# Causal cross-attention, then tree-routed feed-forward attention, with residuals over eight batches

A Trainium2 kernel in raw Bass, and a series of changes to it. Each change is traced through the code, then its result is given.

The kernel runs two blocks over eight batches, each with a prologue ("before"), a loop of seven trips ("batch") and a final pass ("last"). The first block computes multi-head attention with row maxima and stores its sum with the input to `x1_dram`; the second loads that, evaluates three branches of leaf-routed layers, attends among them and adds the residual. PE multiplies and transposes into PSUM rings: `ps_d` with two slots, `ps_a` with three. ACT writes the high part of each split result or the exponentials, DVE writes the low part, maxima and output sums, Pool does residual copies and masks, and SP issues the DMAs. Each ring slot is handed on by a running count, such as `d_full` and `d_done`, that `Order.count` computes from a key's place in its list of uses.

## The inputs

The reference program's inputs, by name, type and shape:

~~~text
x: float32 [8, 512, 256]
ctx_1024: float32 [8, 512, 256]
L0_xattn_Wq: float32 [256, 256]
L0_xattn_Wkv: float32 [256, 512]
L0_xattn_Wout: float32 [256, 256]
L0_xattn_bout: float32 [256]
L0_ffn_q_node_w: float32 [15, 256]
L0_ffn_q_node_b: float32 [15]
L0_ffn_q_w1: float32 [16, 256, 64]
L0_ffn_q_b1: float32 [16, 64]
L0_ffn_q_w2: float32 [16, 64, 256]
L0_ffn_q_b2: float32 [16, 256]
L0_ffn_k_node_w: float32 [15, 256]
L0_ffn_k_node_b: float32 [15]
L0_ffn_k_w1: float32 [16, 256, 64]
L0_ffn_k_b1: float32 [16, 64]
L0_ffn_k_w2: float32 [16, 64, 256]
L0_ffn_k_b2: float32 [16, 256]
L0_ffn_v_node_w: float32 [15, 256]
L0_ffn_v_node_b: float32 [15]
L0_ffn_v_w1: float32 [16, 256, 64]
L0_ffn_v_b1: float32 [16, 64]
L0_ffn_v_w2: float32 [16, 64, 256]
L0_ffn_v_b2: float32 [16, 256]
~~~

## The kernel

This version passes the check below. Parts that the changes do not touch are left out, as marked.

~~~python
from contextlib import ExitStack
import concourse.bass as bass
from concourse import mybir
F32 = mybir.dt.float32
F32R = mybir.dt.float32r
BF16 = mybir.dt.bfloat16
ALU = mybir.AluOpType
ACT = mybir.ActivationFunctionType
AX = mybir.AxisListType
P = 128
B, N, D = 8, 512, 256
H = 16
DH = D // H
HG = 4
G = H // HG
T = N // P
KC = D // P
J = 2 * N
JT = J // P
LEAVES, LEAF_W, NODES = 16, 64, 15
BR = 3
HID = LEAVES * LEAF_W
HT = HID // P
PARTS = 3
PAIRS = ((0, 0), (0, 1), (1, 0), (1, 1), (0, 2), (2, 0))
SK = len(PAIRS) * DH
VW = DH + 1
BIG = 1e30
EPS = 1e-5
SCALE1 = float(DH) ** -0.5
SCALE2 = float(D) ** -0.5
UNITS = G * JT
STILES = H * T
LEAD = 26
S_PER_UNIT = (2, 2, 2, 2, 2, 2, 2, 1)
TAIL = STILES - G * sum(S_PER_UNIT)
STACK = 2 * len(PAIRS)
M_AT = 4
FRONT = [("xT",), ("cT",), ("q",), ("k", 0), ("k", 1), ("v", 0), ("v", 1)]
FRONT_AT = {10: ("xT",), 11: ("cT",), 13: ("q",), 14: ("k", 0), 16: ("k", 1)}
STATS_AT, NORM_AT = 6, 9
def row_tiles(n, count, more):
    tiles = [divmod(m, STILES) for m in range(n, n + count)]
    return [(k, m) for k, m in tiles if k == 0 or more]
def unit_tiles(u, more):
    return row_tiles(LEAD + sum(S_PER_UNIT) * (u // JT) + sum(S_PER_UNIT[:u % JT]), S_PER_UNIT[u % JT], more)
def tail_tiles(part):
    return row_tiles(STILES + LEAD - TAIL + TAIL // 2 * part, TAIL // 2, True)
def uses_d(more):
    keys = []
    for u in range(UNITS):
        keys += [("s",) + n for n in unit_tiles(u, more)]
        if u % JT == 1 and u > JT:
            keys += [("oT", u // JT - 1)]
        if more and u in FRONT_AT:
            keys += [FRONT_AT[u]]
    if not more:
        return keys + [("oT", G - 1), ("dT",), ("out", 0), ("out", 1)]
    return (keys + [("v", 0), ("oT", G - 1), ("v", 1)] + [("s",) + n for n in tail_tiles(0)] + [("dT",)]
            + [("s",) + n for n in tail_tiles(1)] + [("out", 0), ("out", 1)])
def uses_a(more):
    keys = []
    for u in range(UNITS):
        if u + 1 < UNITS or more:
            keys += [("e", (u + 1) % UNITS, h) for h in range(HG)]
        if u % JT == M_AT and (u // JT + 1 < G or more):
            keys += [("m", (u // JT + 1) % G)]
    return keys
def chain_steps(where):
    def mx(n):
        return [("mx", n[0], n[1] // (HG * T))] if n[1] % (HG * T) == HG * T - 1 else []
# ... lines 72 to 92 left out
class Order:
    def __init__(self, before, batch, last):
# ... lines 95 to 98 left out
        for where, keys in (("before", before), ("batch", batch), ("last", last)):
            assert len(self.number[where]) == len(keys), where
    def count(self, at, key):
        return at[1] * self.per + self.number[at[0]][key] + 1
class Ring(Order):
    def __init__(self, slots, *uses):
        super().__init__(*uses)
        self.slots = slots
        assert self.per % slots == 0, self.per
    def slot(self, at, key):
        return self.number[at[0]][key] % self.slots
    def wait_free(self, engine, at, key, emptied, source=None):
        number = self.number[at[0]]
        if source is not None and number[source] > number[key] - self.slots:
            engine.wait_ge(emptied, self.count(at, source))
        elif number[key] >= self.slots:
            engine.wait_ge(emptied, self.count(at, key) - self.slots)
RING_D = Ring(2, FRONT + [("s", 0, n) for n in range(LEAD)], uses_d(True), uses_d(False))
RING_A = Ring(3, [("m", 0)] + [("e", 0, h) for h in range(HG)], uses_a(True), uses_a(False))
CHAIN = Order(*(chain_steps(where) for where in ("before", "batch", "last")))
def uses_f(more):
    return ([("f", 0), ("f", 1)] + ([("yT",)] if more else []) + [("f", 2)] + ([("node",)] if more else [])
            + [("pT", 0), ("pT", 1), ("y",)])
USES_H = [("one", r) for r in range(BR)] + [("h", r, t) for r in range(BR) for t in range(HT)]
RING_H = Ring(3, [], USES_H, USES_H)
RING_F = Ring(2, [("yT",), ("node",)], uses_f(True), uses_f(False))
HIGH_F = Order(*([key for key in uses if key[0] not in ("node", "y")]
# ... lines 126 to 130 left out
def program(nc, x, ctx, wq, wkv, wout, bout, ffn, c_ident, c_mask, c_path, c_flip, out):
    keep = ExitStack()
    with keep:
        def sem(name):
            return keep.enter_context(nc.semaphore(name))
        def sb(name, shape, dt=F32):
            return keep.enter_context(nc.sbuf_tensor(name, shape, dt))
        x1_dram = nc.dram_tensor("x1_dram", (B, N, D), F32, kind="Internal").ap()
# ... lines 139 to 154 left out
        ps_d = keep.enter_context(nc.psum_tensor("ps_d", [P, 2, 1024], F32))
        ps_a = keep.enter_context(nc.psum_tensor("ps_a", [P, 3, 512], F32))
        ps_o = keep.enter_context(nc.psum_tensor("ps_o", [P, 512], F32))
# ... lines 158 to 166 left out
        raw_zeroed, pool_setup, dve_setup = sem("raw_zeroed"), sem("pool_setup"), sem("dve_setup")
        w_high, w_split = sem("w_high"), sem("w_split")
        bias_split, bias_rows = sem("bias_split"), sem("bias_rows")
        node_turned, node_high, node_done = sem("node_turned"), sem("node_high"), sem("node_done")
        var1, rstd1_done, xn_done, res_done = sem("var1"), sem("rstd1_done"), sem("xn_done"), sem("res_done")
        front_high, heads_high = sem("front_high"), sem("heads_high")
        part1_done, parts_done = sem("part1_done"), sem("parts_done")
        stacked = [sem(f"stacked{g}") for g in range(G)]
        max_split, mrow_stacked = sem("max_split"), sem("mrow_stacked")
        masked, pv_done, pv_copied = sem("masked"), sem("pv_done"), sem("pv_copied")
        x1_stored = sem("x1_stored")
        chain, chain2 = sem("chain"), sem("chain2")
        raw2_loaded, w2_high, w2_split = sem("raw2_loaded"), sem("w2_high"), sem("w2_split")
        last_loaded = sem("last_loaded")
# ... lines 181 to 184 left out
        def first_column(jt):
            return 0 if jt < T else P * (jt - T)
        def rows_of(array, b):
            return array[bass.ds(b, 1)].rearrange("o (t p) d -> p (o t) d", p=P)
        def tiles(t):
            return slice(P * t, P * (t + 1))
        def flat(array):
            return array.rearrange("p a b -> p (a b)")
        def both(array, *index):
            return tuple(array[(slice(None), part) + index] for part in (0, 1))
        def product(pe, dst, pairs, first=True, last=True):
            passes = [(w[i], m[j]) for w, m in pairs for i, j in ((1, 0), (0, 1), (0, 0))]
            for n, (w, m) in enumerate(passes):
                mm = pe.matmul(dst, w, m, start=first and n == 0, stop=last and n == len(passes) - 1)
            return mm
        def turn_rows(pe, dst, src):
            for k in range(KC):
                for t in range(T):
                    mm = pe.transpose(dst[:, N * k + P * t:N * k + P * (t + 1)], src[:, t, tiles(k)], identf[:, :])
            return mm
        def low_part(dve, low, src, high):
            return dve.tensor_tensor(low, src, high.bitcast(F32), ALU.subtract)
        def statistics(dve, src, var, signal, steps, at, link):
# ... lines 208 to 213 left out
            link(at, ("ln", 1), last)
            dve.tensor_scalar(var[:, :], mv[:, :, 1], EPS, None, ALU.add).then_inc(signal, 1)
        def normalise(dve, src, dst, signal):
            for t in range(T):
# ... lines 218 to 220 left out
        with ExitStack() as es:
            def sb1(name, shape, dt=F32):
                return es.enter_context(nc.sbuf_tensor(name, shape, dt))
# ... lines 224 to 264 left out
            def d_slot(at, key):
                return ps_d[:, RING_D.slot(at, key), :]
            def a_slot(at, key):
                return ps_a[:, RING_A.slot(at, key), :]
            block = es.enter_context(nc.Block())
            @block.sync
            def _(sp):
                def load(dst, src, signal):
                    sp.dma_start(dst, src).then_inc(signal, 16)
                load(x_in, rows_of(x, 0), x_loaded)
                load(identf[:, :], c_ident, ident_loaded)
# ... lines 276 to 281 left out
                load(bias[:, :], bout.partition_broadcast(P), const_loaded)
                sp.wait_ge(raw_zeroed, 2)
                for r in range(BR):
                    node_w, node_b, w1_d, b1_d, w2_d, b2_d = ffn[r]
# ... lines 286 to 292 left out
                def load_w1(dst, r, signal):
                    for k in range(KC):
                        load(dst[:, HID * k:HID * (k + 1)].rearrange("p (l h) -> p l h", l=LEAVES),
                             ffn[r][2][:, P * k:P * (k + 1), :].rearrange("l p h -> p l h"), signal)
                def load_w2(dst, r, signal):
                    load(dst.rearrange("p (t d) -> p t d", t=HT),
                         ffn[r][4].rearrange("(t a) h d -> (a h) t d", a=2), signal)
                load(raw_out.rearrange("p (k n) -> p k n", k=KC), wout.rearrange("(k p) n -> p k n", p=P), wout_loaded)
                load_w1(raw_ffn, 0, w1q_loaded)
                sp.wait_ge(bias_split, 1)
                sp.wait_ge(pool_setup, 2)
                for k in range(PARTS):
                    load(mk[SK + k:SK + k + 1, :, :], b1p[k], bias_rows)
                    load(b2s[LEAVES * k:LEAVES * (k + 1), :, :], b2p[k][LEAVES * k:LEAVES * (k + 1)], bias_rows)
                def stack(g):
                    rows = slice(HG * DH * (g % 2), HG * DH * (g % 2 + 1))
                    heads = slice(HG * g, HG * (g + 1))
                    for n, (qp, kp) in enumerate(PAIRS):
                        terms = slice(DH * n, DH * (n + 1))
                        f = g // 2
                        load(qs[terms, heads, :], parts[rows, qp, 0, N * f:N * (f + 1)], stacked[g])
                        load(ks[terms, heads, :], parts[rows, kp, 1 + f, :], stacked[g])
                def max_rows(at, g):
                    sp.wait_ge(a_done, RING_A.count(at, ("m", g)))
                    for k in range(2):
                        load(qs[SK + k:SK + k + 1, HG * g:HG * (g + 1), :],
                             mrow[HG * k:HG * (k + 1), :], mrow_stacked)
                def store(at):
                    sp.wait_ge(d_done, RING_D.count(at, ("out", 1)))
                    load(rows_of(x1_dram, at[1]), res[:, :, :], x1_stored)
                for g in range(G):
                    sp.wait_ge(parts_done, 2 + g // 2)
                    stack(g)
                sp.wait_ge(w_split, 4)
                load_w2(raw_ffn, 0, w2q_loaded)
                max_rows(("before", 0), 0)
                with sp.Fori(0, B - 1) as b:
                    at = ("batch", b)
                    sp.wait_ge(res_done, b + 1)
                    sp.wait_ge(xn_done, b + 1)
                    load(x_in, rows_of(x, b + 1), x_loaded)
                    sp.wait_ge(pv_done, UNITS * b + 1)
                    load(ctx_in[:, :, :], rows_of(ctx, b + 1), ctx_loaded)
                    max_rows(at, 1)
                    max_rows(at, 2)
                    sp.wait_ge(parts_done, 3 * b + 5)
                    stack(0)
                    sp.wait_ge(pv_done, UNITS * b + 2 * JT)
                    stack(1)
                    max_rows(at, 3)
                    sp.wait_ge(pv_done, UNITS * b + 3 * JT)
                    stack(2)
                    max_rows(at, 0)
                    sp.wait_ge(pv_done, UNITS * b + 4 * JT)
                    stack(3)
                    store(at)
                at = ("last", B - 1)
                for g in range(G):
                    sp.wait_ge(stacked[g], 16 * STACK * B)
                sp.wait_ge(res_done, B)
                sp.wait_ge(pv_done, UNITS * (B - 1) + 1)
                load_w1(raw2[0], 1, raw2_loaded)
                load_w2(raw2[1], 1, raw2_loaded)
                load_w1(raw2[2], 2, raw2_loaded)
                for g in range(1, G):
                    max_rows(at, g)
                store(at)
                sp.wait_ge(x1_stored, 16 * B)
            @block.gpsimd
            def _(pool):
                for n, (dst, value) in enumerate(((noderaw, 0.0), (nb[:, :], 0.0))):
                    pool.memset(dst, value).then_inc(raw_zeroed, 1)
                    pool.wait_ge(raw_zeroed, n + 1)
                for n, (dst, value) in enumerate((
                        (mk[SK:P, :, :], 0.0), (ohm[SK:P, :, :], 0.0), (ohm[SK:SK + 1, :, :], 1.0),
                        (gates[SK:P, :], 1.0), (ks[SK:SK + 2, :, :], 1.0), (v_sb[:, :, :, DH:VW], 1.0),
                        (half[:, :], -0.5))):
                    pool.memset(dst, value).then_inc(pool_setup, 1)
                    pool.wait_ge(pool_setup, n + 1)
                def rstd_1(b):
                    pool.wait_ge(var1, b + 1)
                    pool.tensor_tensor(rstd[:, :], ve[:, :], half[:, :], ALU.pow).then_inc(rstd1_done, 1)
                def residual(b, stores=None):
                    if stores is not None:
                        pool.wait_ge(x1_stored, stores)
                    pool.wait_ge(x_loaded, 16 * (b + 1))
                    for t in range(T):
                        last = pool.tensor_tensor(res[:, t, :], x_in[:, t, :], bias[:, :], ALU.add)
                    last.then_inc(res_done, 1)
                def causal(at, u):
                    if u % JT >= T:
                        pool.wait_ge(a_done, RING_A.count(at, ("e", u, HG - 1)))
                        pool.tensor_tensor(carrier_p[:, u:u + 1], half[:, 0:1], half[:, 0:1], ALU.add)
                        c = first_column(u % JT)
                        tile = probs[:, u % 3, :, c:c + P]
                        pool.affine_select(tile, tile, [[0, HG], [1, P]], ALU.is_ge, 0.0, base=0,
                                           channel_multiplier=-1).then_inc(masked, 1)
                rstd_1(0)
                pool.wait_ge(const_loaded, 16 * 4)
                residual(0)
                with pool.Fori(0, B - 1) as b:
                    for u in range(UNITS):
                        causal(("batch", b), u)
                        if u == STATS_AT + 1:
                            rstd_1(b + 1)
                    residual(b + 1, stores=16 * (b + 1))
                for u in range(UNITS):
                    causal(("last", B - 1), u)
            @block.scalar
            def _(act):
                def high(at, key, dst, signal):
                    act.wait_ge(d_full, RING_D.count(at, key))
                    act.activation(dst, d_slot(at, key), ACT.Copy).then_inc(signal, 1)
                def weight_high(n):
                    raw, split, loaded = weights[n]
                    act.wait_ge(loaded, 32 if loaded is w1q_loaded else 16)
                    act.activation(flat(split[:, 0, :, :]), raw, ACT.Copy).then_inc(w_high, 1)
                def exps(at, u):
                    own, u, later = at, u % UNITS, u // UNITS
                    c = first_column(u % JT)
                    for h in range(HG):
                        act.wait_ge(a_full, RING_A.count(own, ("e", u, h)))
                        if h == 0 and (u >= 3 or later):
                            act.wait_ge(pv_done, UNITS * (at[1] + later) + (u - 2 if u >= 3 else -1))
                        act.activation(probs[:, u % 3, h, c:N], a_slot(own, ("e", u, h))[:, c:N], ACT.Exp,
                                       scale=SCALE1).then_inc(a_done, 1)
                def max_row(at, g, sent):
                    act.wait_ge(a_full, RING_A.count(at, ("m", g)))
                    if sent is not None:
                        act.wait_ge(mrow_stacked, 32 * sent)
                    act.activation(mrow[:, :], a_slot(at, ("m", g))[0:2 * HG, 0:N // 2].bitcast(BF16),
                                   ACT.Copy).then_inc(a_done, 1)
                def front(at, key):
                    if key == ("xT",):
                        high(at, key, flat(xnT[:, 0, :, :]), front_high)
                    elif key == ("cT",):
                        high(at, key, flat(cT[:, 0, :, :]), front_high)
                    elif key[0] in ("q", "k"):
                        high(at, key, parts[:, 0, FRONT.index(key) - 2, :], part1_done)
                def attention(at, more):
                    b = at[1]
                    for u in range(UNITS):
                        if u + 1 < UNITS or more:
                            exps(at, u + 1)
                        if u % JT == M_AT and (u // JT + 1 < G or more):
                            g = u // JT + 1
                            max_row(at, g % G, G * b + g)
                        if more and u in FRONT_AT:
                            front(at, FRONT_AT[u])
                        if u % JT == JT - 1:
                            g = u // JT
                            act.wait_ge(pv_done, UNITS * b + u + 1)
                            if g > 0:
                                act.wait_ge(d_full, RING_D.count(at, ("oT", g - 1)))
                            act.activation(pv_sb[:, :], ps_o[:, :], ACT.Copy).then_inc(pv_copied, 1)
                    high(at, ("dT",), flat(oT[:, 0, :, :]), heads_high)
# ... lines 449 to 467 left out
            def _(dve):
# ... lines 469 to 474 left out
                def done(at, key):
                    dve.wait_ge(d_done, RING_D.count(at, key))
# ... lines 477 to 509 left out
                def front(at, key, b, after=None):
                    if key == ("xT",):
                        low(at, key, xnT, front_high, 2 * b + 1)
                    elif key == ("cT",):
                        low(at, key, cT, front_high, 2 * b + 2)
                    elif key[0] in ("q", "k"):
                        s, n = take(at, key), FRONT.index(key) - 2
                        dve.wait_ge(part1_done, 3 * b + n + 1)
                        dve.tensor_tensor(rest[:, :], s, parts[:, 0, n, :], ALU.subtract).then_inc(d_done, 1)
                        done(at, key)
                        link(at, key, dve.tensor_copy(parts[:, 1, n, :], rest[:, :]))
                        dve.tensor_tensor(parts[:, 2, n, :], rest[:, :], parts[:, 1, n, :],
                                          ALU.subtract).then_inc(parts_done, 1)
                        dve.wait_ge(parts_done, 3 * b + n + 1)
                    else:
                        c = key[1]
                        s = take(at, key).rearrange("p (t h c) -> p t h c", t=T, h=H)
                        if after is not None:
                            dve.wait_ge(pv_done, after)
                        dve.tensor_copy(v_sb[:, T * c:T * (c + 1), :, 0:DH], s).then_inc(d_done, 1)
                def attention(at, more):
                    b = at[1]
                    for u in range(UNITS):
                        for tile in unit_tiles(u, more):
                            row_max(at, tile)
                        if u % JT == 1 and u > JT:
                            normalise_heads(at, u // JT - 1)
                        if more and u in FRONT_AT:
                            front(at, FRONT_AT[u], b + 1)
                        if more and u == STATS_AT:
                            stats_1(at, b + 1)
                        if more and u == NORM_AT:
                            normalise_1(b + 1)
                    if more:
                        front(at, ("v", 0), b + 1, after=UNITS * (b + 1))
                    normalise_heads(at, G - 1)
                    if more:
                        front(at, ("v", 1), b + 1)
                        for tile in tail_tiles(0):
                            row_max(at, tile)
                    low(at, ("dT",), oT, heads_high, b + 1)
                    if more:
                        for tile in tail_tiles(1):
                            row_max(at, tile)
                    dve.wait_ge(res_done, b + 1)
                    for c in range(2):
                        s = take(at, ("out", c)).rearrange("p (t d) -> p t d", d=D)[:, 0:2, :]
                        rows = res[:, 2 * c:2 * c + 2, :]
                        dve.tensor_tensor(rows, rows, s, ALU.add).then_inc(d_done, 1)
                at0 = ("before", 0)
                dve.memset(ps_o[:, :], 0.0).then_inc(dve_setup, 1)
# ... lines 561 to 580 left out
                low_part(dve, node[:, 1, :, :].rearrange("p k n -> p (k n)"), ps_o[:, 0:KC * 96],
                         node[:, 0, :, :].rearrange("p k n -> p (k n)")).then_inc(node_done, 1)
                weight_low(2)
                weight_low(3)
# ... lines 585 to 593 left out
                weight_low(4)
                with dve.Fori(0, B - 1) as b:
                    attention(("batch", b), True)
                attention(("last", B - 1), False)
            @block.tensor
            def _(pe):
                def open_d(at, key, source=None):
                    RING_D.wait_free(pe, at, key, d_done, source)
                    return d_slot(at, key)
                def open_a(at, key):
                    RING_A.wait_free(pe, at, key, a_done)
                    return a_slot(at, key)
                def row_scores(at, tile):
                    later, n = tile
                    h, t = n // T, n % T
                    if n % (HG * T) == 0:
                        pe.wait_ge(stacked[h // HG], 16 * STACK * (at[1] + later + 1))
                    s = open_d(at, ("s", later, n))
                    q = qs[0:SK, h, tiles(t)]
                    pe.matmul(s[:, 0:N], q, ks[0:SK, h, 0:N], start=True, stop=True)
                    c = N + P * t
                    pe.matmul(s[:, N:c + P], q, ks[0:SK, h, N:c + P], start=True, stop=False)
                    pe.matmul(s[:, c:c + P], identb[:, :], maskb[:, :], start=False, stop=True).then_inc(d_full, 1)
                def turn_max(at, g, number):
                    pe.wait_ge(max_split, number)
                    s = open_a(at, ("m", g))[:, 0:N // 2].bitcast(BF16)
                    for t in range(T):
                        mm = pe.transpose(s[0:2 * HG, tiles(t)], mx2[:, g, t, :, :].rearrange("p k h -> p (k h)"),
                                          identb[:, :])
                    mm.then_inc(a_full, 1)
                def key_scores(at, u, heads):
                    if u % JT == 0 and heads[0] == 0:
                        pe.wait_ge(mrow_stacked, 32 * (G * at[1] + u // JT + 1))
# ... lines 627 to 633 left out
                def weigh(at, u):
# ... lines 635 to 639 left out
                    if u == 0 and at[0] != "before":
                        pe.wait_ge(a_done, RING_A.per * b + len(RING_A.number["before"]))
                        pe.wait_ge(d_done, RING_D.per * b + len(RING_D.number["before"]))
                    elif jt < T:
                        pe.wait_ge(a_done, RING_A.count(at, ("e", u, HG - 1)))
                    else:
                        pe.wait_ge(masked, G * T * b + T * g + jt - T + 1)
                    for h in range(HG):
                        mm = pe.matmul(ps_o[32 * h:32 * h + VW, c:N], v_sb[:, jt, HG * g + h, :],
                                       probs[:, u % 3, h, c:N], start=(jt == 0), stop=(jt == JT - 1))
                    mm.then_inc(pv_done, 1)
                def turn_heads(at, g):
                    pe.wait_ge(pv_copied, G * at[1] + g + 1)
                    s = open_d(at, ("oT", g))
                    for t in range(T):
                        mm = pe.transpose(s[:, tiles(t)], pv_sb[:, tiles(t)], identf[:, :])
                    mm.then_inc(d_full, 1)
                def front(at, key, b):
                    if key == ("xT",):
                        pe.wait_ge(xn_done, b + 1)
                        mm = turn_rows(pe, open_d(at, key), xn)
                    elif key == ("cT",):
                        pe.wait_ge(ctx_loaded, 16 * (b + 1))
                        mm = turn_rows(pe, open_d(at, key), ctx_in)
                    elif key == ("q",):
                        s = open_d(at, key, ("xT",))
                        for f in range(2):
                            mm = product(pe, s[:, N * f:N * (f + 1)],
                                         [(both(wq_sb, k, tiles(f)), both(xnT, k, slice(0, N))) for k in range(KC)])
                    elif key[0] == "k":
                        s, f = open_d(at, key, ("cT",)), key[1]
                        for c, src in enumerate((cT, xnT)):
                            mm = product(pe, s[:, N * c:N * (c + 1)],
                                         [(both(wkv_sb, k, tiles(f)), both(src, k, slice(0, N))) for k in range(KC)])
                    else:
                        s, src = open_d(at, key), (cT, xnT)[key[1]]
                        for t in range(T):
                            mm = product(pe, s[:, D * t:D * (t + 1)],
                                         [(both(src, k, tiles(t)), both(wkv_sb, k, slice(D, 2 * D)))
                                          for k in range(KC)])
                    mm.then_inc(d_full, 1)
                def attention(at, more):
                    b = at[1]
                    for u in range(UNITS):
                        tiles_here = unit_tiles(u, more)
                        for k in range(2):
                            if u + 1 < UNITS or more:
                                key_scores(at, u + 1, (2 * k, 2 * k + 1))
                            for tile in tiles_here[k:k + 1]:
                                row_scores(at, tile)
                        if u % JT == M_AT and (u // JT + 1 < G or more):
                            g = u // JT + 1
                            turn_max(at, g % G, G * b + g + 1)
                        if u % JT == 1 and u > JT:
                            turn_heads(at, u // JT - 1)
                        if more and u in FRONT_AT:
                            front(at, FRONT_AT[u], b + 1)
                        weigh(at, u)
                    if more:
                        front(at, ("v", 0), b + 1)
                    turn_heads(at, G - 1)
                    if more:
                        front(at, ("v", 1), b + 1)
                        for tile in tail_tiles(0):
                            row_scores(at, tile)
                    turn_rows(pe, open_d(at, ("dT",), ("oT", G - 1)), o_sb).then_inc(d_full, 1)
                    if more:
                        for tile in tail_tiles(1):
                            row_scores(at, tile)
                    for c in range(2):
                        s = open_d(at, ("out", c), ("dT",))
                        for k2 in range(2):
                            mm = product(pe, s[:, D * k2:D * (k2 + 1)],
                                         [(both(oT, k, tiles(2 * c + k2)), both(wout_sb, k, slice(0, D)))
                                          for k in range(KC)])
                        mm.then_inc(d_full, 1)
                at0 = ("before", 0)
                pe.wait_ge(ident_loaded, 16)
# ... lines 718 to 746 left out
        with ExitStack() as es:
            def sb2(name, shape, dt=F32):
                return es.enter_context(nc.sbuf_tensor(name, shape, dt))
# ... lines 750 to 757 left out
            hidden = sb2("hidden", [P, 2, HT, N], F32R)
            p2T = hidden
            qk2T = [sb2(f"{r}2T", [P, 2, KC, N], F32R) for r in "qk"]
            v2 = sb2("v2", [P, 2, T, D], F32R)
            onehot = sb2("onehot", [48, BR, N], BF16)
            g0 = sb2("g0", [96, N], BF16)
            carrier_m = sb2("carrier_m", [P, 1])
            nmax, nmaxs = sb2("nmax", [P, T]), sb2("nmaxs", [P, T])
            sums, rs2 = sb2("sums", [P, T]), sb2("rs2", [P, T])
            def h_slot(at, key):
                return ps_a[:, RING_H.slot(at, key), :]
            def f_slot(at, key):
                return ps_d[:, RING_F.slot(at, key), :]
            block = es.enter_context(nc.Block())
            @block.sync
            def _(sp):
                def load(dst, src, signal):
                    sp.dma_start(dst, src).then_inc(signal, 16)
                load(x1n, rows_of(x1_dram, 0), x1_loaded)
                sp.wait_ge(w2_split, 1)
                load(raw2[3].rearrange("p (t d) -> p t d", t=HT),
                     ffn[2][4].rearrange("(t a) h d -> (a h) t d", a=2), last_loaded)
                def store(at):
                    sp.wait_ge(f_done, RING_F.count(at, ("y",)))
                    load(rows_of(out, at[1]), res, stored)
                with sp.Fori(0, B - 1) as b:
                    sp.wait_ge(x1_moved, b + 1)
                    sp.wait_ge(yn_done, b + 1)
                    load(x1n, rows_of(x1_dram, b + 1), x1_loaded)
                    store(("batch", b))
                store(("last", B - 1))
                sp.wait_ge(stored, 16 * B)
            @block.gpsimd
            def _(pool):
                def rstd_2(b):
                    pool.wait_ge(var2, b + 1)
                    pool.tensor_tensor(rstd[:, :], ve[:, :], half[:, :], ALU.pow).then_inc(rstd2_done, 1)
                def move(b, stores=None):
                    if stores is not None:
                        pool.wait_ge(stored, stores)
                    pool.wait_ge(x1_loaded, 16 * (b + 1))
                    pool.tensor_tensor(carrier_m[:, :], half[:, 0:1], half[:, 0:1], ALU.add)
                    pool.tensor_copy(res, x1n).then_inc(x1_moved, 1)
                rstd_2(0)
                pool.wait_ge(w2_split, 2)
                move(0)
                with pool.Fori(0, B - 1) as b:
                    rstd_2(b + 1)
                    move(b + 1, stores=16 * (b + 1))
            @block.scalar
            def _(act):
                def high(at, key, dst):
                    act.wait_ge(f_full, RING_F.count(at, key))
                    act.activation(dst, f_slot(at, key), ACT.Copy).then_inc(f_high, 1)
                def weight_high(n):
                    if n < 3:
                        act.wait_ge(raw2_loaded, 16 * 5)
                    else:
                        act.wait_ge(last_loaded, 16)
                    act.activation(flat(splits[n][:, 0, :, :]), raw2[n], ACT.Copy).then_inc(w2_high, 1)
                def feedforward(at, more):
                    b = at[1]
                    for r in range(BR):
                        for t in range(HT):
                            act.wait_ge(h_full, RING_H.count(at, ("h", r, t)))
                            act.activation(hidden[:, 0, t, :], h_slot(at, ("h", r, t)), ACT.Relu).then_inc(h_high, 1)
                        if r < 2:
                            high(at, ("f", r), flat(qk2T[r][:, 0, :, :]))
                    if more:
                        high(at, ("yT",), flat(yT[:, 0, :, :]))
                    for t in range(T):
                        act.wait_ge(x_max, T * b + t + 1)
                        act.activation(p2[:, t, :], ps_o[:, :], ACT.Exp, bias=nmaxs[:, t:t + 1], scale=SCALE2,
                                       accum_out=sums[:, t:t + 1]).then_inc(x_done, 1)
                    high(at, ("f", 2), flat(v2[:, 0, :, :]))
                    for c in range(2):
                        high(at, ("pT", c), flat(p2T[:, 0, 2 * c:2 * c + 2, :]))
                for n in range(3):
                    weight_high(n)
                high(("before", 0), ("yT",), flat(yT[:, 0, :, :]))
                weight_high(3)
                with act.Fori(0, B - 1) as b:
                    feedforward(("batch", b), True)
                feedforward(("last", B - 1), False)
            @block.vector
            def _(dve):
                def link(at, key, ins):
                    ins.then_inc(chain2, 1)
                    dve.wait_ge(chain2, CHAIN2.count(at, key))
                def take(at, key):
                    dve.wait_ge(f_full, RING_F.count(at, key))
                    return f_slot(at, key)
                def low(at, key, split):
                    s = take(at, key)
                    dve.wait_ge(f_high, HIGH_F.count(at, key))
                    low_part(dve, flat(split[:, 1, :, :]), s, flat(split[:, 0, :, :])).then_inc(f_done, 1)
                def weight_low(n):
                    dve.wait_ge(w2_high, n + 1)
# ... lines 856 to 862 left out
                def decisions(at, b):
                    s = take(at, ("node",))
                    dve.tensor_scalar(g0[:, :], s[0:96, 0:N], nb[:, 0:1], 0.0, ALU.add, ALU.is_ge).then_inc(f_done, 1)
                    dve.wait_ge(f_done, RING_F.count(at, ("node",)))
                    dve.tensor_scalar(gates[0:96, :], g0[:, :], flip[:, 0:1], None,
                                      ALU.not_equal).then_inc(gates_done, 1)
                def feedforward(at, more):
                    b = at[1]
                    for r in range(BR):
                        dve.wait_ge(h_full, RING_H.count(at, ("one", r)))
                        dve.tensor_scalar(onehot[:, r, :], h_slot(at, ("one", r))[0:48], 0.0, None,
                                          ALU.max).then_inc(h_done, 1)
# ... lines 875 to 898 left out
                    for c in range(2):
                        s = take(at, ("pT", c))
                        dve.wait_ge(f_high, HIGH_F.count(at, ("pT", c)))
                        low_part(dve, flat(p2T[:, 1, 2 * c:2 * c + 2, :]), s,
                                 flat(p2T[:, 0, 2 * c:2 * c + 2, :])).then_inc(f_done, 1)
                    dve.wait_ge(x_done, T * b + T)
                    link(at, ("sum",), dve.reciprocal(rs2[:, :], sums[:, :]))
                    dve.wait_ge(x1_moved, b + 1)
                    s = take(at, ("y",)).rearrange("p (t d) -> p t d", d=D)
                    for t in range(T):
                        last = dve.scalar_tensor_tensor(out=res[:, t, :], in0=s[:, t, :], scalar=rs2[:, t:t + 1],
                                                        in1=res[:, t, :], op0=ALU.mult, op1=ALU.add)
                    last.then_inc(f_done, 1)
                at0 = ("before", 0)
                stats_2(at0, 0)
# ... lines 914 to 919 left out
                weight_low(3)
                with dve.Fori(0, B - 1) as b:
                    feedforward(("batch", b), True)
                feedforward(("last", B - 1), False)
            @block.tensor
            def _(pe):
                def open_f(at, key, source=None):
                    RING_F.wait_free(pe, at, key, f_done, source)
                    return f_slot(at, key)
                def open_h(at, key):
                    RING_H.wait_free(pe, at, key, h_done)
                    return h_slot(at, key)
                def turned(at, b):
                    pe.wait_ge(yn_done, b + 1)
                    turn_rows(pe, open_f(at, ("yT",)), y_sb).then_inc(f_full, 1)
                def decide(at):
                    s = open_f(at, ("node",), ("yT",))
                    product(pe, s[0:96, 0:N], [(both(node, k, slice(0, 96)), both(yT, k, slice(0, N)))
                                               for k in range(KC)]).then_inc(f_full, 1)
                def hidden_layer(at, r):
                    for t in range(HT):
                        s = open_h(at, ("h", r, t))
                        product(pe, s, [(both(w1[r], k, tiles(t)), both(yT, k, slice(0, N))) for k in range(KC)],
                                last=False)
                        pe.matmul(s, mk[:, HT * r + t, :], gates[:, :], start=False, stop=True).then_inc(h_full, 1)
                def feedforward(at, more):
# ... lines 946 to 950 left out
                    for r in range(2):
# ... lines 952 to 955 left out
                        for t in range(HT):
                            pe.wait_ge(h_done, RING_H.count(at, ("h", r, t)))
                            for k in range(KC):
                                product(pe, s[:, N * k:N * (k + 1)],
# ... lines 960 to 964 left out
                        mm.then_inc(f_full, 1)
                    pe.wait_ge(w2_split, 4)
                    hidden_layer(at, 2)
                    if more:
                        turned(at, b + 1)
                    pe.wait_ge(h_done, RING_H.count(at, ("h", 2, HT - 1)))
                    v = open_f(at, ("f", 2), ("f", 1))
                    for t in range(T):
                        s = v[:, D * t:D * (t + 1)]
                        product(pe, s, [(both(hidden, j, tiles(t)), both(w2[2], j, slice(0, D))) for j in range(HT)],
                                last=False)
                        mm = pe.matmul(s, onehot[:, 2, tiles(t)], b2s[:, 2, :], start=False, stop=True)
                        if t == T - 1:
# ... lines 978 to 986 left out
                        pe.wait_ge(x_done, T * b + 2 * c + 2)
                        for t in range(2):
                            for j in range(T):
                                mm = pe.transpose(s[:, N * t + P * j:N * t + P * (j + 1)],
                                                  p2[:, 2 * c + t, tiles(j)], identf[:, :])
                        mm.then_inc(f_full, 1)
                    s = open_f(at, ("y",), ("pT", 0))
                    for t in range(T):
                        if t == 2:
                            pe.wait_ge(f_done, RING_F.count(at, ("pT", 1)))
                        mm = product(pe, s[:, D * t:D * (t + 1)],
                                     [(both(p2T, t, tiles(j)), both(v2, j, slice(0, D))) for j in range(T)])
                    mm.then_inc(f_full, 1)
                at0 = ("before", 0)
                turned(at0, 0)
                decide(at0)
# ... lines 1003 to 1019 left out
_FFN = ["node_w", "node_b", "w1", "b1", "w2", "b2"]
_INS = (["x", "ctx_1024", "L0_xattn_Wq", "L0_xattn_Wkv", "L0_xattn_Wout", "L0_xattn_bout"]
        + [f"L0_ffn_{r}_{n}" for r in "qkv" for n in _FFN])
def by_column(w):
    return w.reshape(D, G, HG, DH).transpose(0, 1, 3, 2).reshape(D, D)
def kernel(**inputs):
# ... lines 1026 to 1032 left out
    for name in _INS + list(consts):
# ... lines 1034 to 1040 left out
        args.append(nc.dram_tensor(f"in_{name}_dram", a.shape, _mybir.dt.from_np(a.dtype), kind="ExternalInput").ap())
    out = nc.dram_tensor("out_0_dram", (B, N, D), _mybir.dt.float32, kind="ExternalOutput").ap()
# ... lines 1043 to 1047 left out
~~~

## The check

Each version is built for the chip and then run in the instruction-level simulator with its race detector on. The run must end, and the outputs must be finite and agree with the reference within bounds. A version can fail by a data race (a PSUM bank conflict among them), a semaphore race, a deadlock, NaN or inf, wrong values, a read of memory that it has not written, or a refusal by the build. The simulator fills memory that was never written with NaN and refuses most reads of bytes that still belong to an earlier tile.

## Change 1, to the kernel above

~~~diff
--- before.py
+++ after.py
@@ -933,7 +933,8 @@
                     pe.wait_ge(yn_done, b + 1)
                     turn_rows(pe, open_f(at, ("yT",)), y_sb).then_inc(f_full, 1)
                 def decide(at):
-                    s = open_f(at, ("node",), ("yT",))
+                    pe.wait_ge(f_done, RING_F.count(at, ("yT",)))
+                    s = open_f(at, ("node",))
                     product(pe, s[0:96, 0:N], [(both(node, k, slice(0, 96)), both(yT, k, slice(0, N)))
                                                for k in range(KC)]).then_inc(f_full, 1)
                 def hidden_layer(at, r):
@@ -968,7 +969,8 @@
                     if more:
                         turned(at, b + 1)
                     pe.wait_ge(h_done, RING_H.count(at, ("h", 2, HT - 1)))
-                    v = open_f(at, ("f", 2), ("f", 1))
+                    pe.wait_ge(f_done, RING_F.count(at, ("f", 1)))
+                    v = open_f(at, ("f", 2))
                     for t in range(T):
                         s = v[:, D * t:D * (t + 1)]
                         product(pe, s, [(both(hidden, j, tiles(t)), both(w2[2], j, slice(0, D))) for j in range(HT)],
@@ -990,10 +992,10 @@
                                 mm = pe.transpose(s[:, N * t + P * j:N * t + P * (j + 1)],
                                                   p2[:, 2 * c + t, tiles(j)], identf[:, :])
                         mm.then_inc(f_full, 1)
-                    s = open_f(at, ("y",), ("pT", 0))
+                    s = open_f(at, ("y",))
+                    pe.wait_ge(f_done, RING_F.count(at, ("f", 2)))
                     for t in range(T):
-                        if t == 2:
-                            pe.wait_ge(f_done, RING_F.count(at, ("pT", 1)))
+                        pe.wait_ge(f_done, RING_F.count(at, ("pT", t // 2)))
                         mm = product(pe, s[:, D * t:D * (t + 1)],
                                      [(both(p2T, t, tiles(j)), both(v2, j, slice(0, D))) for j in range(T)])
                     mm.then_inc(f_full, 1)
~~~

For ("node",), ("f", 2) and ("y",), the change replaces `open_f`'s source argument with explicit `f_done` waits, adding ("f", 2) and a per-tile ("pT", t // 2) wait. Two things are to be checked: whether every `f_done` count awaited is reached without DVE first needing the product held back, and whether each product starts only after its operands and its `ps_d` slot are ready in every phase.

`RING_F` has two slots, and `open_f` waits for the count two below a key's own. `uses_f(True)` lists ("f", 0), ("f", 1), ("yT",), ("f", 2), ("node",), ("pT", 0), ("pT", 1), ("y",). ("node",) awaits ("yT",): 1 in "before", and in "batch" its slot wait's own value. ("f", 2) awaits ("f", 1), two places back in "batch" and one in "last", where the source branch picked the same count. `open_f(at, ("y",))` asks for ("pT", 0), past ("f", 2). No awaited maximum rises, and DVE's loop over `take(at, ("pT", c))` precedes its `take(at, ("y",))`, so ("pT", 1) never needs the product held back.

For ("pT", c) DVE waits for `f_high`, then `low_part` writes `p2T[:, 1, 2 * c:2 * c + 2, :]` and raises `f_done`. With t // 2 running 0, 0, 1, 1, tile t has both halves before its product; `v2` has the lower ("f", 2) count. In "last" the slot of ("f", 2) belonged to ("f", 0), counted before ("f", 1). The slot of ("y",) belonged to ("pT", 0).

Verdict: it passes the check.

Result: the version passed the check.

## Change 2, on top of change 1

~~~diff
--- before.py
+++ after.py
@@ -107,11 +107,8 @@
         assert self.per % slots == 0, self.per
     def slot(self, at, key):
         return self.number[at[0]][key] % self.slots
-    def wait_free(self, engine, at, key, emptied, source=None):
-        number = self.number[at[0]]
-        if source is not None and number[source] > number[key] - self.slots:
-            engine.wait_ge(emptied, self.count(at, source))
-        elif number[key] >= self.slots:
+    def wait_free(self, engine, at, key, emptied):
+        if self.number[at[0]][key] >= self.slots:
             engine.wait_ge(emptied, self.count(at, key) - self.slots)
 RING_D = Ring(2, FRONT + [("s", 0, n) for n in range(LEAD)], uses_d(True), uses_d(False))
 RING_A = Ring(3, [("m", 0)] + [("e", 0, h) for h in range(HG)], uses_a(True), uses_a(False))
@@ -597,8 +594,8 @@
                 attention(("last", B - 1), False)
             @block.tensor
             def _(pe):
-                def open_d(at, key, source=None):
-                    RING_D.wait_free(pe, at, key, d_done, source)
+                def open_d(at, key):
+                    RING_D.wait_free(pe, at, key, d_done)
                     return d_slot(at, key)
                 def open_a(at, key):
                     RING_A.wait_free(pe, at, key, a_done)
@@ -662,12 +659,14 @@
                         pe.wait_ge(ctx_loaded, 16 * (b + 1))
                         mm = turn_rows(pe, open_d(at, key), ctx_in)
                     elif key == ("q",):
-                        s = open_d(at, key, ("xT",))
+                        pe.wait_ge(d_done, RING_D.count(at, ("xT",)))
+                        s = open_d(at, key)
                         for f in range(2):
                             mm = product(pe, s[:, N * f:N * (f + 1)],
                                          [(both(wq_sb, k, tiles(f)), both(xnT, k, slice(0, N))) for k in range(KC)])
                     elif key[0] == "k":
-                        s, f = open_d(at, key, ("cT",)), key[1]
+                        pe.wait_ge(d_done, RING_D.count(at, ("cT",)))
+                        s, f = open_d(at, key), key[1]
                         for c, src in enumerate((cT, xnT)):
                             mm = product(pe, s[:, N * c:N * (c + 1)],
                                          [(both(wkv_sb, k, tiles(f)), both(src, k, slice(0, N))) for k in range(KC)])
@@ -702,12 +701,14 @@
                         front(at, ("v", 1), b + 1)
                         for tile in tail_tiles(0):
                             row_scores(at, tile)
-                    turn_rows(pe, open_d(at, ("dT",), ("oT", G - 1)), o_sb).then_inc(d_full, 1)
+                    pe.wait_ge(d_done, RING_D.count(at, ("oT", G - 1)))
+                    turn_rows(pe, open_d(at, ("dT",)), o_sb).then_inc(d_full, 1)
                     if more:
                         for tile in tail_tiles(1):
                             row_scores(at, tile)
+                    pe.wait_ge(d_done, RING_D.count(at, ("dT",)))
                     for c in range(2):
-                        s = open_d(at, ("out", c), ("dT",))
+                        s = open_d(at, ("out", c))
                         for k2 in range(2):
                             mm = product(pe, s[:, D * k2:D * (k2 + 1)],
                                          [(both(oT, k, tiles(2 * c + k2)), both(wout_sb, k, slice(0, D)))
@@ -761,7 +762,6 @@
             v2 = sb2("v2", [P, 2, T, D], F32R)
             onehot = sb2("onehot", [48, BR, N], BF16)
             g0 = sb2("g0", [96, N], BF16)
-            carrier_m = sb2("carrier_m", [P, 1])
             nmax, nmaxs = sb2("nmax", [P, T]), sb2("nmaxs", [P, T])
             sums, rs2 = sb2("sums", [P, T]), sb2("rs2", [P, T])
             def h_slot(at, key):
@@ -796,7 +796,6 @@
                     if stores is not None:
                         pool.wait_ge(stored, stores)
                     pool.wait_ge(x1_loaded, 16 * (b + 1))
-                    pool.tensor_tensor(carrier_m[:, :], half[:, 0:1], half[:, 0:1], ALU.add)
                     pool.tensor_copy(res, x1n).then_inc(x1_moved, 1)
                 rstd_2(0)
                 pool.wait_ge(w2_split, 2)
@@ -923,8 +922,8 @@
                 feedforward(("last", B - 1), False)
             @block.tensor
             def _(pe):
-                def open_f(at, key, source=None):
-                    RING_F.wait_free(pe, at, key, f_done, source)
+                def open_f(at, key):
+                    RING_F.wait_free(pe, at, key, f_done)
                     return f_slot(at, key)
                 def open_h(at, key):
                     RING_H.wait_free(pe, at, key, h_done)
~~~

The change drops the `source` argument from `wait_free`, `open_d` and `open_f`, writes those waits out on `d_done`, and removes `carrier_m` with its Pool instruction. Two things are to be checked: whether each product or transpose still follows both its operand's `d_done` count and its slot's release, and whether `tensor_copy(res, x1n)` in `move` stays ordered after `stored` and `x1_loaded` without the instruction before it.

`wait_free` now waits only for the count `self.slots` below a key's own, two for `RING_D` and `RING_F`. In "before" ("xT",), ("cT",), ("q",), ("k", 0) are numbers 0 to 3, so the slot waits of ("q",) and ("k", 0) equal the written ones, 1 and 2. In "batch" six score tiles and ("cT",) stand between ("xT",) and ("q",), so the slot wait is the higher. In "last" ("oT", 3), ("dT",), ("out", 0), ("out", 1) adjoin; slot waits alone stop short of ("oT", 3) and ("dT",), and the two written waits supply those counts. In "batch" two tail tiles stand before ("dT",) and two more before ("out", 0), so the slot waits are already past them. `attention` on DVE serves these keys in the same order, so each count arrives.

`move` issues `pool.wait_ge(stored, stores)`, `pool.wait_ge(x1_loaded, 16 * (b + 1))` and then the copy, so the copy stands behind both waits in Pool's own stream. The removed `tensor_tensor` had no `then_inc`, wrote only `carrier_m`, and no printed line reads that. SP loads the next `x1n` after `x1_moved`, so one load at a time counts on `x1_loaded`, and 16 * (b + 1) means all landed.

Verdict: it passes the check.

Result: the version passed the check.

## Change 3, on top of change 1

~~~diff
--- before.py
+++ after.py
@@ -933,8 +933,7 @@
                     pe.wait_ge(yn_done, b + 1)
                     turn_rows(pe, open_f(at, ("yT",)), y_sb).then_inc(f_full, 1)
                 def decide(at):
-                    pe.wait_ge(f_done, RING_F.count(at, ("yT",)))
-                    s = open_f(at, ("node",))
+                    s = open_f(at, ("node",), ("yT",))
                     product(pe, s[0:96, 0:N], [(both(node, k, slice(0, 96)), both(yT, k, slice(0, N)))
                                                for k in range(KC)]).then_inc(f_full, 1)
                 def hidden_layer(at, r):
~~~

The change makes `decide` pass ("yT",) to `open_f` as the source again, instead of waiting on `f_done` for it separately. Two things are to be checked: whether in the "before" phase `wait_free` makes PE wait for both halves of `yT` before the product, and whether in "batch" the branch it takes covers both `yT` and the release of the slot for ("node",).

The "before" list gives ("yT",) number 0 and ("node",) number 1. With two slots, `number[source] > number[key] - self.slots` reads 0 > -1, so PE waits for `self.count(at, source)`, which is 1. ACT's `high` writes `yT[:, 0, :, :]` and raises `f_high`; DVE's `low` waits for `f_high`, subtracts into half 1 and only then raises `f_done`. That count therefore stands for both halves, and `turned(at0, 0)` is issued before `decide(at0)`, so it is reached without the product.

In `uses_f(True)`, ("yT",), ("f", 2), ("node",) follow each other, so ("yT",) lies exactly two places back and the strict comparison is false. The `elif` branch then waits for `self.count(at, key) - self.slots`, which is the count of ("yT",), 8 * b + 5. Two places apart also means the same slot of `ps_d`: its last owner is ("yT",) itself, and `low` reads it after ACT has finished, so one count releases the slot and delivers the operand. ("f", 2) occupies the other slot.

Verdict: it passes the check.

Result: the version passed the check.

## Change 4, to the kernel above

~~~diff
--- before.py
+++ after.py
@@ -702,12 +702,14 @@
                         front(at, ("v", 1), b + 1)
                         for tile in tail_tiles(0):
                             row_scores(at, tile)
-                    turn_rows(pe, open_d(at, ("dT",), ("oT", G - 1)), o_sb).then_inc(d_full, 1)
+                    pe.wait_ge(d_done, RING_D.count(at, ("oT", G - 1)))
+                    turn_rows(pe, open_d(at, ("dT",)), o_sb).then_inc(d_full, 1)
                     if more:
                         for tile in tail_tiles(1):
                             row_scores(at, tile)
+                    pe.wait_ge(d_done, RING_D.count(at, ("dT",)))
                     for c in range(2):
-                        s = open_d(at, ("out", c), ("dT",))
+                        s = open_d(at, ("out", c))
                         for k2 in range(2):
                             mm = product(pe, s[:, D * k2:D * (k2 + 1)],
                                          [(both(oT, k, tiles(2 * c + k2)), both(wout_sb, k, slice(0, D)))
~~~

The change replaces the source arguments of the ("dT",) and ("out", c) `open_d` calls with explicit `d_done` waits ahead of them, leaving `open_d` its slot wait. Two things are to be checked: whether the ("oT", G - 1) count guarantees that `o_sb` is complete before `turn_rows`, and whether the ("dT",) wait plus the slot waits protect `oT` and `ps_d` in both "batch" and "last".

In "last" the keys end ("oT", 3), ("dT",), ("out", 0), ("out", 1). For ("dT",) the kernel's `wait_free` found its source one place back, nearer than two slots, and waited for the count of ("oT", G - 1): the value now written out. In "batch" ("v", 1) and two tail tiles stand between, since `TAIL` is 64 - 4 * 15 = 4, and the slot wait names the first tail tile, past ("oT", 3). The highest count ahead of `turn_rows` is therefore unchanged in both phases, and DVE calls `normalise_heads(at, G - 1)` before `low(at, ("dT",), oT, heads_high, b + 1)`, so it needs no ("dT",).

For the outputs in "last", the slot waits name ("oT", 3) and ("dT",); the written wait lifts ("out", 0) to ("dT",), its old source's count. In "batch" the slot waits name the two tiles of `tail_tiles(1)`, already past ("dT",). DVE runs `low` on `oT` before those `row_max` calls and before `take(at, ("out", c))`, so PE's wait is met, and `open_d` still guards each slot of `ps_d`.

Verdict: it passes the check.

Result: the version passed the check.

## Change 5, on top of change 2

~~~diff
--- before.py
+++ after.py
@@ -167,8 +167,7 @@
         node_turned, node_high, node_done = sem("node_turned"), sem("node_high"), sem("node_done")
         var1, rstd1_done, xn_done, res_done = sem("var1"), sem("rstd1_done"), sem("xn_done"), sem("res_done")
         front_high, heads_high = sem("front_high"), sem("heads_high")
-        part1_done, parts_done = sem("part1_done"), sem("parts_done")
-        stacked = [sem(f"stacked{g}") for g in range(G)]
+        part1_done, parts_done, stacked = sem("part1_done"), sem("parts_done"), sem("stacked")
         max_split, mrow_stacked = sem("max_split"), sem("mrow_stacked")
         masked, pv_done, pv_copied = sem("masked"), sem("pv_done"), sem("pv_copied")
         x1_stored = sem("x1_stored")
@@ -301,14 +300,17 @@
                 for k in range(PARTS):
                     load(mk[SK + k:SK + k + 1, :, :], b1p[k], bias_rows)
                     load(b2s[LEAVES * k:LEAVES * (k + 1), :, :], b2p[k][LEAVES * k:LEAVES * (k + 1)], bias_rows)
-                def stack(g):
+                def stack(b, g, after=None):
+                    sp.wait_ge(parts_done, 3 * b + 2 + g // 2)
+                    if after is not None:
+                        sp.wait_ge(pv_done, after)
                     rows = slice(HG * DH * (g % 2), HG * DH * (g % 2 + 1))
                     heads = slice(HG * g, HG * (g + 1))
                     for n, (qp, kp) in enumerate(PAIRS):
                         terms = slice(DH * n, DH * (n + 1))
                         f = g // 2
-                        load(qs[terms, heads, :], parts[rows, qp, 0, N * f:N * (f + 1)], stacked[g])
-                        load(ks[terms, heads, :], parts[rows, kp, 1 + f, :], stacked[g])
+                        load(qs[terms, heads, :], parts[rows, qp, 0, N * f:N * (f + 1)], stacked)
+                        load(ks[terms, heads, :], parts[rows, kp, 1 + f, :], stacked)
                 def max_rows(at, g):
                     sp.wait_ge(a_done, RING_A.count(at, ("m", g)))
                     for k in range(2):
@@ -318,8 +320,7 @@
                     sp.wait_ge(d_done, RING_D.count(at, ("out", 1)))
                     load(rows_of(x1_dram, at[1]), res[:, :, :], x1_stored)
                 for g in range(G):
-                    sp.wait_ge(parts_done, 2 + g // 2)
-                    stack(g)
+                    stack(0, g)
                 sp.wait_ge(w_split, 4)
                 load_w2(raw_ffn, 0, w2q_loaded)
                 max_rows(("before", 0), 0)
@@ -332,20 +333,15 @@
                     load(ctx_in[:, :, :], rows_of(ctx, b + 1), ctx_loaded)
                     max_rows(at, 1)
                     max_rows(at, 2)
-                    sp.wait_ge(parts_done, 3 * b + 5)
-                    stack(0)
-                    sp.wait_ge(pv_done, UNITS * b + 2 * JT)
-                    stack(1)
+                    stack(b + 1, 0, after=UNITS * b + JT)
+                    stack(b + 1, 1, after=UNITS * b + 2 * JT)
                     max_rows(at, 3)
-                    sp.wait_ge(pv_done, UNITS * b + 3 * JT)
-                    stack(2)
+                    stack(b + 1, 2, after=UNITS * b + 3 * JT)
                     max_rows(at, 0)
-                    sp.wait_ge(pv_done, UNITS * b + 4 * JT)
-                    stack(3)
+                    stack(b + 1, 3, after=UNITS * b + 4 * JT)
                     store(at)
                 at = ("last", B - 1)
-                for g in range(G):
-                    sp.wait_ge(stacked[g], 16 * STACK * B)
+                sp.wait_ge(stacked, 16 * STACK * G * B)
                 sp.wait_ge(res_done, B)
                 sp.wait_ge(pv_done, UNITS * (B - 1) + 1)
                 load_w1(raw2[0], 1, raw2_loaded)
@@ -604,7 +600,7 @@
                     later, n = tile
                     h, t = n // T, n % T
                     if n % (HG * T) == 0:
-                        pe.wait_ge(stacked[h // HG], 16 * STACK * (at[1] + later + 1))
+                        pe.wait_ge(stacked, 16 * STACK * (G * (at[1] + later) + h // HG + 1))
                     s = open_d(at, ("s", later, n))
                     q = qs[0:SK, h, tiles(t)]
                     pe.matmul(s[:, 0:N], q, ks[0:SK, h, 0:N], start=True, stop=True)
~~~

The change merges the `stacked` semaphores into one running count and moves the `parts_done` and `pv_done` waits into `stack`, with a `pv_done` wait for group 0. Two things are to be checked: whether each `stacked` threshold in `row_scores` implies that all of that group's loads have landed, and whether `stack`'s waits protect `parts`, `qs` and `ks` and can be met in SP's program order.

Each `stack` call issues `2 * len(PAIRS)` = 12 loads, every one adding 16 to the single `stacked`. The first threshold in `row_scores` is 16 * 12 * (0 + 0 + 1) = 192. In SP's `for g in range(G)` loop ahead of its `Fori`, `stack(0, g)` waits for `3 * b + 2 + g // 2`, which is 2 for groups 0 and 1, and `after` is None, so group 1's twelve loads follow group 0's with no wait for a landing.

By the Trainium skill, "DMA: Bandwidth & Descriptors", a later DMA may finish before an earlier one. Eleven loads of group 0 and one of group 1 also make 192, so PE can pass and multiply `qs` and `ks` rows still in flight, on a chip too.

In "batch", 3 * b + 5 and 3 * b + 6 are the next batch's ("k", 0) and ("k", 1), and `after` asks for 32 * b + 8 to 32 * b + 32, each group's last unit. ("m", 2) is turned in unit 12, behind `weigh` of unit 7, so the added wait is met. These waits guard sources and old readers; none holds group 1's loads back until group 0's have landed.

Verdict: it fails with a semaphore race.

Result: the version failed with a semaphore race.

~~~text
SemaphoreRace: PE (I-2329) waits for semaphore $138 stacked >= 192, which can be met by SP (I-98) (incremented it to 16), SP (I-99) (incremented it to 32), SP (I-100) (incremented it to 48), SP (I-101) (incremented it to 64), SP (I-102) (incremented it to 80), SP (I-103) (incremented it to 96), SP (I-104) (incremented it to 112), SP (I-105) (incremented it to 128), SP (I-106) (incremented it to 144), SP (I-107) (incremented it to 160), SP (I-108) (incremented it to 176), SP (I-109) (incremented it to 192) and also by SP (I-102) (incremented it to 80), SP (I-103) (incremented it to 96), SP (I-104) (incremented it to 112), SP (I-105) (incremented it to 128), SP (I-106) (incremented it to 144), SP (I-107) (incremented it to 160), SP (I-108) (incremented it to 176), SP (I-109) (incremented it to 192), SP (I-111) (incremented it to 208), SP (I-112) (incremented it to 224), SP (I-113) (incremented it to 240), SP (I-114) (incremented it to 256): on hardware the wait may pass after either.
~~~
